# Start-up of the two-layer graph kernel: array warm-up matmuls, reordered weight and bias folding on TensorE and ScalarE, and a merged last attention pass

A Trainium2 kernel in raw Bass, reviewed for correctness before it was run.

## The reference

~~~python
import numpy as np
import jax
import jax.numpy as jnp
def _softmax(x, axis=-1):
    return jax.nn.softmax(x, axis=axis)
def _gelu(x):
    return jax.nn.gelu(x, approximate=True)
def _silu(x):
    return jax.nn.silu(x)
def _sigmoid(x):
    return jax.nn.sigmoid(x)
def _layernorm(x, axis=-1, eps=1e-05):
    m = jnp.mean(x, axis=axis, keepdims=True)
    v = jnp.var(x, axis=axis, keepdims=True)
    return (x - m) / jnp.sqrt(v + eps)
def _scatter_add(tgt, idx, src, axis=0):
    return tgt.at[idx].add(src)
def _segment_sum(src, seg, n):
    return jax.ops.segment_sum(src, seg, n)
kernel_name = 'mk_adj_resnorm_d2_adj_r2_b9aadf'
def setup_inputs(seed: int=0):
    np.random.seed(seed)
    _w = jnp.asarray
    def _rec_inputs():
        import jax
        import jax.numpy as jnp
        _gk = jax.random.key(seed)
        x = 7.22e-05 + 1 * jax.random.normal(jax.random.fold_in(_gk, 1), (16, 512, 256), jnp.float32)
        _a = jax.random.bernoulli(jax.random.fold_in(_gk, 2), 0.00390625, (16, 512, 512))
        _a = jnp.logical_or(_a, jnp.swapaxes(_a, -1, -2))
        _a = jnp.logical_or(_a, jnp.eye(512, dtype=bool))
        _af = _a.astype(jnp.float32)
        _af = _af * jax.random.uniform(jax.random.fold_in(_gk, 3), (16, 512, 512), jnp.float32, 0.05, 1)
        adj = _af
        return (x, adj)
    x, adj = _rec_inputs()
    def _L0_gnn_setup():
        import jax, jax.numpy as jnp
        import numpy as np
        key = jax.random.key(seed)
        k1, k2, k3 = jax.random.split(key, 3)
        B, N, F, D = (8, 1024, 256, 256)
        x = jax.random.normal(k1, (B, N, F), dtype=jnp.float32)
        a = jax.random.uniform(k2, (B, N, N), dtype=jnp.float32)
        kernel = jax.random.normal(k3, (F, D), dtype=jnp.float32) * (1.0 / np.sqrt(F))
        return {'x': x, 'a': a, 'kernel': kernel}
    _L0_gnn_all = _L0_gnn_setup()
    _L0_gnn_in = {k: v for k, v in _L0_gnn_all.items() if k in ('kernel',)}
    del _L0_gnn_all
    def _L1_gnn_setup():
        import jax, jax.numpy as jnp
        import numpy as np
        B, N, D = (8, 1024, 256)
        key = jax.random.key(seed)
        ks = jax.random.split(key, 8)
        scale = 0.5 / np.sqrt(D)
        x = jax.random.normal(ks[0], (B, N, D), dtype=jnp.float32)
        adj = jax.random.uniform(ks[1], (B, N, N), dtype=jnp.float32)
        Wq_w = jax.random.normal(ks[2], (D, D), dtype=jnp.float32) * scale
        Wk_w = jax.random.normal(ks[3], (D, D), dtype=jnp.float32) * scale
        Wv_w = jax.random.normal(ks[4], (D, D), dtype=jnp.float32) * scale
        Wq_b = jnp.zeros((D,), dtype=jnp.float32)
        Wk_b = jnp.zeros((D,), dtype=jnp.float32)
        Wv_b = jnp.zeros((D,), dtype=jnp.float32)
        return {'x': x, 'adj': adj, 'Wq_w': Wq_w, 'Wq_b': Wq_b, 'Wk_w': Wk_w, 'Wk_b': Wk_b, 'Wv_w': Wv_w, 'Wv_b': Wv_b}
    _L1_gnn_all = _L1_gnn_setup()
    _L1_gnn_in = {k: v for k, v in _L1_gnn_all.items() if k in ('Wq_w', 'Wq_b', 'Wk_w', 'Wk_b', 'Wv_w', 'Wv_b')}
    del _L1_gnn_all
    return {'x': x, 'adj': adj, 'L0_gnn_kernel': _L0_gnn_in['kernel'], 'L1_gnn_Wq_w': _L1_gnn_in['Wq_w'], 'L1_gnn_Wq_b': _L1_gnn_in['Wq_b'], 'L1_gnn_Wk_w': _L1_gnn_in['Wk_w'], 'L1_gnn_Wk_b': _L1_gnn_in['Wk_b'], 'L1_gnn_Wv_w': _L1_gnn_in['Wv_w'], 'L1_gnn_Wv_b': _L1_gnn_in['Wv_b']}
def reference(x, adj, L0_gnn_kernel, L1_gnn_Wq_w, L1_gnn_Wq_b, L1_gnn_Wk_w, L1_gnn_Wk_b, L1_gnn_Wv_w, L1_gnn_Wv_b):
    import jax
    import jax.numpy as jnp
    def _L0_gnn_ref(x, a, kernel):
        import jax, jax.numpy as jnp
        import numpy as np
        t = jnp.einsum('bnm,bmf->bnf', a, x)
        out = jnp.einsum('bnf,fd->bnd', t, kernel)
        out = jax.nn.relu(out)
        mask = (jnp.sum((x != 0).astype(jnp.float32), axis=-1, keepdims=True) > 0).astype(jnp.float32)
        return out * mask
    def _L1_gnn_ref(x, adj, Wq_w, Wq_b, Wk_w, Wk_b, Wv_w, Wv_b):
        import jax, jax.numpy as jnp
        import numpy as np
        B, N, D = (8, 1024, 256)
        query = jnp.einsum('bnd,od->bno', x, Wq_w) + Wq_b
        keyt = jnp.einsum('bnd,od->bno', x, Wk_w) + Wk_b
        value = jnp.einsum('bnd,od->bno', x, Wv_w) + Wv_b
        weight = jnp.einsum('bqd,bkd->bqk', query, keyt)
        weight = adj * jnp.exp(weight)
        weight = weight / jnp.sum(weight, axis=2, keepdims=True)
        return jnp.einsum('bqk,bkd->bqd', weight, value)
    x = _layernorm(x + _L0_gnn_ref(x, adj, L0_gnn_kernel), axis=-1)
    x = _layernorm(x + _L1_gnn_ref(x, adj, L1_gnn_Wq_w, L1_gnn_Wq_b, L1_gnn_Wk_w, L1_gnn_Wk_b, L1_gnn_Wv_w, L1_gnn_Wv_b), axis=-1)
    return x
_drawn_inputs = setup_inputs
def setup_inputs(seed=0):
    import zlib
    import numpy as np
    out = dict(_drawn_inputs(seed))
    spreads = {'L1_gnn_Wq_b': (0.0, 0.1), 'L1_gnn_Wk_b': (0.0, 0.1), 'L1_gnn_Wv_b': (0.0, 0.1)}
    factors = {}
    for name, (base, spread) in spreads.items():
        noise = np.random.default_rng([zlib.crc32(name.encode()), seed]).standard_normal(out[name].shape)
        drawn = base * np.exp(spread * noise) if base else spread * noise
        out[name] = jnp.asarray(drawn.astype(out[name].dtype))
    for name, factor in factors.items():
        out[name] = (out[name] * factor).astype(out[name].dtype)
    return out
~~~

## The kernel before

This version passed the check below.

~~~python
import concourse.bass as bass
from concourse import mybir
from contextlib import ExitStack
P = 128
GRAPHS = 16
NODES = 512
FEATURES = 256
BLOCKS = NODES // P
CHUNKS = FEATURES // P
HALF = NODES // 2
VCOLS = FEATURES + 2
BANK = 512
EPS = 1e-5
def build(nc, x, adj_t, w0, wq_bq, wk, wv_t, bq_rep, bk_col, bv_rep, identity, out):
    f32, f32r = mybir.dt.float32, mybir.dt.float32r
    ALU, ACT, AX = mybir.AluOpType, mybir.ActivationFunctionType, mybir.AxisListType
    with ExitStack() as ctx:
        def sbuf(name, shape, dtype=f32):
            return ctx.enter_context(nc.sbuf_tensor(name, shape, dtype))
        def sem(name):
            return ctx.enter_context(nc.semaphore(name))
        adj = sbuf("adj", [P, 2, BLOCKS, NODES])
        xin = sbuf("xin", [P, 2, BLOCKS, FEATURES])
        adj_h = sbuf("adj_h", [P, BLOCKS, NODES], f32r)
        adj_l = sbuf("adj_l", [P, BLOCKS, NODES], f32r)
        x_h = sbuf("x_h", [P, 2, BLOCKS, FEATURES], f32r)
        x_l = sbuf("x_l", [P, 2, BLOCKS, FEATURES], f32r)
        t_h = sbuf("t_h", [P, 2, CHUNKS, HALF], f32r)
        t_l = sbuf("t_l", [P, 2, CHUNKS, HALF], f32r)
        r = sbuf("r", [P, BLOCKS, FEATURES])
        x1 = sbuf("x1", [P, BLOCKS, FEATURES])
        x1b = sbuf("x1b", [P, BLOCKS, FEATURES])
        x1t_h = sbuf("x1t_h", [P, CHUNKS, NODES], f32r)
        x1t_l = sbuf("x1t_l", [P, CHUNKS, NODES], f32r)
        y_h = sbuf("y_h", [P, CHUNKS, NODES], f32r)
        y_l = sbuf("y_l", [P, CHUNKS, NODES], f32r)
        v_h = sbuf("v_h", [P, BLOCKS, VCOLS], f32r)
        v_l = sbuf("v_l", [P, BLOCKS, VCOLS], f32r)
        c_key = sbuf("c_key", [P, BLOCKS])
        expo = sbuf("expo", [P, BLOCKS, NODES])
        wgt = sbuf("wgt", [P, BLOCKS, NODES])
        wgt_h = sbuf("wgt_h", [P, BLOCKS, NODES], f32r)
        wgt_l = sbuf("wgt_l", [P, BLOCKS, NODES], f32r)
        u = sbuf("u", [P, BLOCKS, FEATURES])
        yout = sbuf("yout", [P, 2, BLOCKS, FEATURES])
        xmax = sbuf("xmax", [P, BLOCKS])
        mask = sbuf("mask", [P, BLOCKS])
        neg_half = sbuf("neg_half", [P, BLOCKS])
        stats1 = sbuf("stats1", [P, BLOCKS, 6])
        mv1 = sbuf("mv1", [P, BLOCKS, 2])
        var1 = sbuf("var1", [P, BLOCKS])
        rstd1 = sbuf("rstd1", [P, BLOCKS])
        mrstd1 = sbuf("mrstd1", [P, BLOCKS])
        shift1 = sbuf("shift1", [P, BLOCKS])
        rsum = sbuf("rsum", [P, BLOCKS])
        stats2 = sbuf("stats2", [P, BLOCKS, 6])
        mv2 = sbuf("mv2", [P, BLOCKS, 2])
        var2 = sbuf("var2", [P, BLOCKS])
        rstd2 = sbuf("rstd2", [P, BLOCKS])
        shift2 = sbuf("shift2", [P, BLOCKS])
        ident = sbuf("ident", [P, P])
        w0_f = sbuf("w0_f", [P, CHUNKS, FEATURES])
        w0_h = sbuf("w0_h", [P, CHUNKS, FEATURES], f32r)
        w0_l = sbuf("w0_l", [P, CHUNKS, FEATURES], f32r)
        wq_f = sbuf("wq_f", [P, CHUNKS, VCOLS])
        wk_f = sbuf("wk_f", [P, CHUNKS, FEATURES])
        wv_f = sbuf("wv_f", [P, CHUNKS, VCOLS])
        wv_h = sbuf("wv_h", [P, CHUNKS, VCOLS], f32r)
        wv_l = sbuf("wv_l", [P, CHUNKS, VCOLS], f32r)
        wqk_h = sbuf("wqk_h", [P, CHUNKS, FEATURES], f32r)
        wqk_l = sbuf("wqk_l", [P, CHUNKS, FEATURES], f32r)
        bqr = sbuf("bqr", [P, CHUNKS, P])
        bkc = sbuf("bkc", [P, CHUNKS])
        bv = sbuf("bv", [P, FEATURES])
        y_bias = sbuf("y_bias", [P, CHUNKS])
        bqbk = sbuf("bqbk", [P, 1])
        psum = ctx.enter_context(nc.psum_tensor("psum", [P, 8, BANK], f32))
        Y_BANK = [0, 1]
        V_BANK = 2
        S_BANK = [6, 7, 0, 1]
        T_BANK = [2, 3]
        T0_BANK = [[2, 3], [6, 7]]
        O_BANK = [4, 5]
        X1T_BANK = [4, 5]
        Q_BANK = [6, 7, 3, 2]
        FOLD_BANK = [0, 1]
        BIAS_BANK = 6
        x_in = [sem("x_in0"), sem("x_in1")]
        adj_in = [sem("adj_in0"), sem("adj_in1")]
        x0_in = [sem(f"x0_in{k}") for k in range(BLOCKS)]
        adj0_in = [sem(f"adj0_in{k}") for k in range(BLOCKS)]
        stored = [sem("stored0"), sem("stored1")]
        last_stored = [sem("last_stored0"), sem("last_stored1")]
        w0_in, wk_in, wq_in, wv_in, bv_in, id_in = (
            sem(n) for n in ("w0_in", "wk_in", "wq_in", "wv_in", "bv_in", "id_in"))
        bk_in, bqr_in = sem("bk_in"), sem("bqr_in")
        const_set, w0h_out, w0l_out = sem("const_set"), sem("w0h_out"), sem("w0l_out")
        fold_mm, bias_mm, bias_out = sem("fold_mm"), sem("bias_mm"), sem("bias_out")
        wqkh_out, wqkl_out = sem("wqkh_out"), sem("wqkl_out")
        wvc_out, wvh_out, wvl_out = sem("wvc_out"), sem("wvh_out"), sem("wvl_out")
        x0h_out, x0l_out = sem("x0h_out"), sem("x0l_out")
        xh_out, xl_out = sem("xh_out"), sem("xl_out")
        adjh_out, adjl_out = sem("adjh_out"), sem("adjl_out")
        t_mm, th_out, tl_out = sem("t_mm"), sem("th_out"), sem("tl_out")
        o_mm, r_out = sem("o_mm"), sem("r_out")
        mask_max, mask_out = sem("mask_max"), sem("mask_out")
        mv1_out, var1_out = sem("mv1_out"), sem("var1_out")
        rstd1_out, mrstd1_out = sem("rstd1_out"), sem("mrstd1_out")
        shift1_out, x1_out, x1_out_act = sem("shift1_out"), sem("x1_out"), sem("x1_out_act")
        x1b_out = sem("x1b_out")
        x1t_mm, x1th_out, x1tl_out = sem("x1t_mm"), sem("x1th_out"), sem("x1tl_out")
        y_mm, yh_out, yl_out = sem("y_mm"), sem("yh_out"), sem("yl_out")
        v_mm, vh_out, vl_out = sem("v_mm"), sem("vh_out"), sem("vl_out")
        c_out = sem("c_out")
        s_mm, exp_out = sem("s_mm"), sem("exp_out")
        wgt_out, wgth_out, wgtl_out = sem("wgt_out"), sem("wgth_out"), sem("wgtl_out")
        q_mm, rsum_out, u_out = sem("q_mm"), sem("rsum_out"), sem("u_out")
        mv2_out, var2_out, rstd2_out, shift2_out = sem("mv2_out"), sem("var2_out"), sem("rstd2_out"), sem("shift2_out")
        norm_out, norm_out_dve = sem("norm_out"), sem("norm_out_dve")
        def reach(engine, semaphore, i, m, each, nth):
            value = m * each + nth
            if isinstance(i, int):
                if i * each + value > 0:
                    engine.wait_ge(semaphore, i * each + value)
            else:
                engine.wait_ge(semaphore, i * each + value)
        def reach_dma(engine, by_parity, i, m, earlier=0):
            value = 16 * (m // 2 + 1 - earlier)
            if isinstance(i, int):
                if 8 * i + value > 0:
                    engine.wait_ge(by_parity[m % 2], 8 * i + value)
            else:
                engine.wait_ge(by_parity[m % 2], i * 8 + value)
        def exists(i, m):
            return not isinstance(i, int) or 0 <= i + m < GRAPHS
        def is_first(i, m):
            return isinstance(i, int) and i + m == 0
        def is_last(i, m):
            return isinstance(i, int) and i + m == GRAPHS - 1
        def each_turn(engine, turn):
            for b in range(-1, 2):
                turn(0, b)
            with engine.Fori(1, GRAPHS // 2 - 1) as pair:
                for m in range(2):
                    turn(pair * 2, m)
            for b in range(GRAPHS - 2, GRAPHS + 1):
                turn(0, b)
        def graph(dram, i, m):
            return dram[bass.ds(i + m, 1), :, :].rearrange("g p n -> (g p) n")
        def t_in_psum(i, m, half):
            if is_first(i, m):
                return psum[:, T0_BANK[half][0]:T0_BANK[half][0] + CHUNKS, 0:HALF]
            return psum[:, T_BANK[half], :].rearrange("p (c n) -> p c n", c=CHUNKS)
        def passes(high, low, moving_high, moving_low):
            return ((high, moving_high), (high, moving_low), (low, moving_high))
        def low_last(high, low, moving_high, moving_low):
            return ([(high, mv, c) for c in range(CHUNKS) for mv in (moving_high, moving_low)]
                    + [(low, moving_high, c) for c in range(CHUNKS)])
        block = ctx.enter_context(nc.Block())
        @block.sync
        def _(sp):
            def load_x(i, m):
                sp.dma_start(xin[:, m % 2].rearrange("p k f -> p (k f)"), graph(x, i, m)).then_inc(x_in[m % 2], 16)
            def store_pair(pair):
                cols = slice(2 * pair * FEATURES, 2 * (pair + 1) * FEATURES)
                sp.dma_start(out[GRAPHS - 1, :, cols],
                             yout[:, (GRAPHS - 1) % 2, 2 * pair:2 * pair + 2, :].rearrange("p k f -> p (k f)")
                             ).then_inc(last_stored[pair], 16)
            def load_adj(i, m):
                sp.dma_start(adj[:, m % 2].rearrange("p k n -> p (k n)"), graph(adj_t, i, m)).then_inc(adj_in[m % 2], 16)
            for k in range(BLOCKS):
                sp.dma_start(xin[:, 0, k, :], x[0, :, k * FEATURES:(k + 1) * FEATURES]).then_inc(x0_in[k], 16)
                sp.dma_start(adj[:, 0, k, :], adj_t[0, :, k * NODES:(k + 1) * NODES]).then_inc(adj0_in[k], 16)
            for tile, dram, loaded in ((w0_f, w0, w0_in), (wk_f, wk, wk_in), (wq_f, wq_bq, wq_in), (wv_f, wv_t, wv_in)):
                sp.dma_start(tile[:, :, :].rearrange("p k f -> p (k f)"), dram).then_inc(loaded, 16)
            sp.dma_start(ident[:, :], identity).then_inc(id_in, 16)
            sp.dma_start(bkc[:, :], bk_col).then_inc(bk_in, 16)
            sp.dma_start(bqr[:, :, :].rearrange("p k f -> p (k f)"), bq_rep).then_inc(bqr_in, 16)
            sp.dma_start(bv[:, :], bv_rep).then_inc(bv_in, 16)
            load_x(0, 1)
            load_adj(0, 1)
            def turn(i, m):
                if exists(i, m) and exists(i, m + 2):
                    reach(sp, r_out, i, m, 2, 2)
                    load_x(i, m + 2)
                if exists(i, m - 1):
                    if is_last(i, m - 1):
                        sp.wait_ge(norm_out, 2 * GRAPHS)
                        sp.wait_ge(norm_out_dve, 1)
                        store_pair(1)
                    else:
                        reach(sp, norm_out, i, m - 1, 2, 2)
                        sp.dma_start(graph(out, i, m - 1), yout[:, (m - 1) % 2].rearrange("p k f -> p (k f)")
                                     ).then_inc(stored[(m - 1) % 2], 16)
                if exists(i, m) and exists(i, m + 2):
                    reach(sp, wgt_out, i, m, 4, 4)
                    load_adj(i, m + 2)
                if is_last(i, m):
                    sp.wait_ge(norm_out, 2 * GRAPHS - 1)
                    store_pair(0)
            each_turn(sp, turn)
            sp.wait_ge(stored[0], 16 * GRAPHS // 2)
            sp.wait_ge(stored[1], 16 * (GRAPHS // 2 - 1))
            for pair in range(2):
                sp.wait_ge(last_stored[pair], 16)
        @block.tensor
        def _(pe):
            def fold_weights():
                pe.wait_ge(wk_in, 16)
                pe.wait_ge(wq_in, 16)
                for c in range(CHUNKS):
                    for o in range(CHUNKS):
                        last = nc.tensor.matmul(psum[:, FOLD_BANK[c], 0:VCOLS], wk_f[:, o, c * P:(c + 1) * P],
                                                wq_f[:, o, :], start=(o == 0), stop=(o == CHUNKS - 1))
                last.then_inc(fold_mm, 1)
            def fold_biases():
                pe.wait_ge(bk_in, 16)
                pe.wait_ge(bqr_in, 16)
                for c in range(CHUNKS):
                    for o in range(CHUNKS):
                        nc.tensor.matmul(psum[:, BIAS_BANK, c:c + 1], wq_f[:, o, c * P:(c + 1) * P], bkc[:, o:o + 1],
                                         start=(o == 0), stop=(o == CHUNKS - 1))
                for o in range(CHUNKS):
                    last = nc.tensor.matmul(psum[:, BIAS_BANK, CHUNKS:CHUNKS + 1], bqr[:, o, :], bkc[:, o:o + 1],
                                            start=(o == 0), stop=(o == CHUNKS - 1))
                last.then_inc(bias_mm, 1)
            def make_y(i, m):
                def add_high(fo, c):
                    for w in (wqk_h, wqk_l):
                        nc.tensor.matmul(psum[:, Y_BANK[fo], :], w[:, c, fo * P:(fo + 1) * P], x1t_h[:, c, :],
                                         start=(c == 0 and w is wqk_h), stop=False)
                def add_low(fo, c):
                    return nc.tensor.matmul(psum[:, Y_BANK[fo], :], wqk_h[:, c, fo * P:(fo + 1) * P], x1t_l[:, c, :],
                                            start=False, stop=(c == CHUNKS - 1))
                for c in range(CHUNKS):
                    reach(pe, x1th_out, i, m, 2, c + 1)
                    add_high(0, c)
                add_high(1, 0)
                for c in range(CHUNKS):
                    reach(pe, x1tl_out, i, m, 2, c + 1)
                    last = add_low(0, c)
                last.then_inc(y_mm, 1)
                add_high(1, 1)
                for c in range(CHUNKS):
                    last = add_low(1, c)
                last.then_inc(y_mm, 1)
            def make_v(i, m):
                reach(pe, u_out, i, m - 1, 4, 4)
                for k in range(BLOCKS):
                    rows = slice(k * P, (k + 1) * P)
                    for n, (st, mv, c) in enumerate(low_last(x1t_h, x1t_l, wv_h, wv_l)):
                        last = nc.tensor.matmul(psum[:, V_BANK + k, 0:VCOLS], st[:, c, rows], mv[:, c, :],
                                                start=(n == 0), stop=(n == 3 * CHUNKS - 1))
                    if k % 2:
                        last.then_inc(v_mm, 1)
            def make_scores(i, m):
                reach(pe, yh_out, i, m, 2, 2)
                reach(pe, yl_out, i, m, 2, 2)
                for k in range(BLOCKS):
                    rows = slice(k * P, (k + 1) * P)
                    for n, (st, mv, c) in enumerate(low_last(y_h, y_l, x1t_h, x1t_l)):
                        last = nc.tensor.matmul(psum[:, S_BANK[k], :], st[:, c, rows], mv[:, c, :],
                                                start=(n == 0), stop=(n == 3 * CHUNKS - 1))
                    last.then_inc(s_mm, 1)
            def add_to_t(bank, parity, half, f, k):
                nodes = slice(half * HALF, (half + 1) * HALF)
                cols = slice(f * P, (f + 1) * P)
                for n, (st, mv) in enumerate(passes(x_h, x_l, adj_h, adj_l)):
                    last = nc.tensor.matmul(bank, st[:, parity, k, cols], mv[:, k, nodes],
                                            start=(k == 0 and n == 0), stop=(k == BLOCKS - 1 and n == 2))
                return last
            def make_t(i, m):
                if is_first(i, m):
                    for k in range(BLOCKS):
                        pe.wait_ge(x0h_out, k + 1)
                        pe.wait_ge(x0l_out, k + 1)
                        pe.wait_ge(adjh_out, k + 1)
                        pe.wait_ge(adjl_out, k + 1)
                        for half in range(2):
                            for f in range(CHUNKS):
                                last = add_to_t(psum[:, T0_BANK[half][f], 0:HALF], 0, half, f, k)
                            if k == BLOCKS - 1:
                                last.then_inc(t_mm, 1)
                else:
                    reach(pe, xh_out, i, m, 1, 0)
                    reach(pe, xl_out, i, m, 1, 0)
                    reach(pe, vl_out, i, m - 1, 2, 2)
                    for half in range(2):
                        for f in range(CHUNKS):
                            for k in range(BLOCKS):
                                if half == 0 and f == 0:
                                    reach(pe, adjh_out, i, m, 4, k + 1)
                                    reach(pe, adjl_out, i, m, 4, k + 1)
                                last = add_to_t(psum[:, T_BANK[half], f * HALF:(f + 1) * HALF], m % 2, half, f, k)
                        last.then_inc(t_mm, 1)
            def make_o(i, m):
                for half in range(2):
                    reach(pe, th_out, i, m, 2, half + 1)
                    for k in range(2):
                        rows = slice(k * P, (k + 1) * P)
                        for n, (st, mv, c) in enumerate(low_last(t_h, t_l, w0_h, w0_l)):
                            if k == 0 and n == 2 * CHUNKS:
                                reach(pe, tl_out, i, m, 2, half + 1)
                            last = nc.tensor.matmul(psum[:, O_BANK[half], k * FEATURES:(k + 1) * FEATURES],
                                                    st[:, half, c, rows], mv[:, c, :],
                                                    start=(n == 0), stop=(n == 3 * CHUNKS - 1))
                    last.then_inc(o_mm, 1)
            def make_attention(i, m, queries, keys=range(BLOCKS)):
                if queries[0] == 0:
                    reach(pe, vh_out, i, m, 2, 2)
                    reach(pe, vl_out, i, m, 2, 2)
                for k in keys:
                    if queries[0] == 0:
                        reach(pe, wgth_out, i, m, 4, k + 1)
                        reach(pe, wgtl_out, i, m, 4, k + 1)
                    for q in queries:
                        for n, (st, mv) in enumerate(passes(wgt_h, wgt_l, v_h, v_l)):
                            last = nc.tensor.matmul(psum[:, Q_BANK[q], 0:VCOLS], st[:, k, q * P:(q + 1) * P], mv[:, k, :],
                                                    start=(k == 0 and n == 0), stop=(k == BLOCKS - 1 and n == 2))
                        if k == BLOCKS - 1:
                            last.then_inc(q_mm, 1)
            def make_x1t(i, m, half):
                reach(pe, x1_out, i, m, 2, half + 1)
                for k in (2 * half, 2 * half + 1):
                    if k % 2:
                        reach(pe, x1_out_act, i, m, 2, half + 1)
                    for c in range(CHUNKS):
                        last = nc.tensor.transpose(psum[:, X1T_BANK[c], k * P:(k + 1) * P],
                                                   x1[:, k, c * P:(c + 1) * P], ident[:, :])
                if half == 1:
                    last.then_inc(x1t_mm, 1)
            def turn(i, m):
                if exists(i, m):
                    if is_first(i, m):
                        pe.wait_ge(wqkh_out, 1)
                        pe.wait_ge(wqkl_out, 1)
                    make_y(i, m)
                    if is_first(i, m):
                        pe.wait_ge(wvh_out, 1)
                        pe.wait_ge(wvl_out, 1)
                    make_v(i, m)
                    make_scores(i, m)
                if exists(i, m + 1):
                    make_t(i, m + 1)
                    if is_first(i, m + 1):
                        pe.wait_ge(w0h_out, 1)
                        pe.wait_ge(w0l_out, 1)
                    make_o(i, m + 1)
                    if is_first(i, m + 1):
                        fold_weights()
                if is_last(i, m):
                    make_attention(i, m, (0, 1, 2))
                    make_attention(i, m, (3,))
                elif exists(i, m):
                    for q in range(3):
                        make_attention(i, m, (q,))
                if exists(i, m + 1):
                    if is_first(i, m + 1):
                        pe.wait_ge(id_in, 16)
                    make_x1t(i, m + 1, 0)
                    if exists(i, m):
                        make_attention(i, m, (3,), (0,))
                    make_x1t(i, m + 1, 1)
                    if exists(i, m):
                        make_attention(i, m, (3,), range(1, BLOCKS))
                    if is_first(i, m + 1):
                        fold_biases()
            each_turn(pe, turn)
        @block.scalar
        def _(act):
            flat = lambda t: t[:, :, :].rearrange("p a b -> p (a b)")
            nc.scalar.preload_act_table(ACT.Exp)
            def split_x(i, m):
                reach_dma(act, x_in, i, m, earlier=(m + 1) % 2)
                nc.scalar.activation(x_h[:, m % 2], xin[:, m % 2], ACT.Copy).then_inc(xh_out, 1)
            def split_adj(i, m, k):
                if k == 0:
                    reach_dma(act, adj_in, i, m, earlier=(m + 1) % 2)
                nc.scalar.activation(adj_h[:, k, :], adj[:, m % 2, k, :], ACT.Copy).then_inc(adjh_out, 1)
            for k in range(BLOCKS):
                act.wait_ge(x0_in[k], 16)
                nc.scalar.activation(x_h[:, 0, k], xin[:, 0, k], ACT.Copy).then_inc(x0h_out, 1)
                act.wait_ge(adj0_in[k], 16)
                nc.scalar.activation(adj_h[:, k, :], adj[:, 0, k, :], ACT.Copy).then_inc(adjh_out, 1)
            def normalise(i, m, pair):
                reach(act, shift2_out, i, m, 2, pair + 1)
                if pair == 0:
                    reach_dma(act, stored, i, m - 2)
                for k in ((3,) if is_last(i, m) and pair == 1 else (2 * pair, 2 * pair + 1)):
                    last = nc.scalar.activation(yout[:, m % 2, k, :], u[:, k, :], ACT.Identity,
                                                bias=shift2[:, k:k + 1], scale=rstd2[:, k:k + 1])
                last.then_inc(norm_out, 1)
            def turn(i, m):
                now, after = exists(i, m), exists(i, m + 1)
                if after and not is_first(i, m + 1):
                    split_adj(i, m + 1, 0)
                    split_adj(i, m + 1, 1)
                for fo in range(CHUNKS):
                    if now:
                        if is_first(i, m) and fo == 0:
                            act.wait_ge(bias_out, 1)
                        reach(act, y_mm, i, m, 2, fo + 1)
                        nc.scalar.activation(y_h[:, fo, :], psum[:, Y_BANK[fo], :], ACT.Identity,
                                             bias=y_bias[:, fo:fo + 1]).then_inc(yh_out, 1)
                    if after and not is_first(i, m + 1):
                        split_adj(i, m + 1, 2 + fo)
                if is_first(i, m + 1):
                    act.wait_ge(w0_in, 16)
                    nc.scalar.activation(flat(w0_h), flat(w0_f), ACT.Copy).then_inc(w0h_out, 1)
                if now:
                    for pair in range(2):
                        reach(act, v_mm, i, m, 2, pair + 1)
                        nc.scalar.activation(v_h[:, 2 * pair:2 * pair + 2, 0:FEATURES],
                                             psum[:, V_BANK + 2 * pair:V_BANK + 2 * pair + 2, 0:FEATURES],
                                             ACT.Copy).then_inc(vh_out, 1)
                if exists(i, m - 1) and not is_last(i, m):
                    if not is_last(i, m - 1):
                        normalise(i, m - 1, 0)
                    normalise(i, m - 1, 1)
                def split_weights(k):
                    reach(act, wgt_out, i, m, 4, k + 1)
                    nc.scalar.activation(wgt_h[:, k, :], wgt[:, k, :], ACT.Copy).then_inc(wgth_out, 1)
                if now:
                    reach(act, c_out, i, m, 1, 1)
                    for k in range(BLOCKS):
                        reach(act, s_mm, i, m, 4, k + 1)
                        nc.scalar.activation(expo[:, k, :], psum[:, S_BANK[k], :], ACT.Exp,
                                             bias=c_key[:, k:k + 1]).then_inc(exp_out, 1)
                        if k:
                            split_weights(k - 1)
                    split_weights(BLOCKS - 1)
                if after:
                    for half in range(2):
                        reach(act, t_mm, i, m + 1, 2, half + 1)
                        nc.scalar.activation(t_h[:, half], t_in_psum(i, m + 1, half), ACT.Copy).then_inc(th_out, 1)
                        if half == 0 and exists(i, m + 2):
                            split_x(i, m + 2)
                if after:
                    for half in range(2):
                        k = 2 * half + 1
                        reach(act, shift1_out, i, m + 1, 2, half + 1)
                        nc.scalar.activation(x1[:, k, :], r[:, k, :], ACT.Identity, bias=shift1[:, k:k + 1],
                                             scale=mrstd1[:, k:k + 1]).then_inc(x1_out_act, 1)
                if is_first(i, m + 1):
                    act.wait_ge(fold_mm, 1)
                    nc.scalar.activation(wqk_h[:, :, :], psum[:, 0:2, 0:FEATURES], ACT.Copy).then_inc(wqkh_out, 1)
                    act.wait_ge(wvc_out, 1)
                    nc.scalar.activation(flat(wv_h), flat(wv_f), ACT.Copy).then_inc(wvh_out, 1)
                if after:
                    reach(act, x1t_mm, i, m + 1, 1, 1)
                    for c in range(CHUNKS):
                        nc.scalar.activation(x1t_h[:, c, :], psum[:, X1T_BANK[c], :], ACT.Copy).then_inc(x1th_out, 1)
                if is_last(i, m):
                    normalise(i, m - 1, 0)
                    normalise(i, m - 1, 1)
                    normalise(i, m, 0)
            each_turn(act, turn)
        @block.vector
        def _(dve):
            flat = lambda t: t[:, :, :].rearrange("p a b -> p (a b)")
            as32 = lambda ap: ap.bitcast(f32)
            nc.vector.memset(neg_half[:, :], -0.5).then_inc(const_set, 1)
            nc.vector.memset(as32(v_h[:, :, FEATURES:FEATURES + 1]), 1.0)
            nc.vector.memset(as32(v_h[:, :, FEATURES + 1:VCOLS]), 0.0)
            nc.vector.memset(as32(v_l[:, :, FEATURES:VCOLS]), 0.0)
            def find_mask(i, m):
                if is_first(i, m):
                    for k in range(BLOCKS):
                        dve.wait_ge(x0_in[k], 16)
                else:
                    reach_dma(dve, x_in, i, m, earlier=(m + 1) % 2)
                nc.vector.tensor_reduce(xmax[:, :], xin[:, m % 2], AX.X, ALU.max,
                                        apply_absolute_value=True).then_inc(mask_max, 1)
                reach(dve, mask_max, i, m, 1, 1)
                nc.vector.tensor_scalar(mask[:, :], xmax[:, :], 0.0, None, ALU.is_gt).then_inc(mask_out, 1)
            def add_attention(i, m, queries):
                for q in queries:
                    reach(dve, q_mm, i, m, 4, q + 1)
                    nc.vector.reciprocal(rsum[:, q:q + 1], psum[:, Q_BANK[q], FEATURES:FEATURES + 1]).then_inc(rsum_out, 1)
                if queries[0] == 0:
                    reach(dve, x1b_out, i, m, 1, 1)
                for q in queries:
                    reach(dve, rsum_out, i, m, 4, q + 1)
                    nc.vector.scalar_tensor_tensor(u[:, q, :], psum[:, Q_BANK[q], 0:FEATURES], rsum[:, q:q + 1],
                                                   x1b[:, q, :], ALU.mult, ALU.add).then_inc(u_out, 1)
            def sum_statistics(i, m, queries):
                for q in queries:
                    reach(dve, u_out, i, m, 4, q + 1)
                    nc.vector.bn_stats(stats2[:, q, :], u[:, q, :])
            def find_variances(i, m, pairs):
                dve.drain()
                for pair in pairs:
                    for q in (2 * pair, 2 * pair + 1):
                        last = nc.vector.bn_aggr(mv2[:, q, :], stats2[:, q, :])
                    last.then_inc(mv2_out, 1)
                for pair in pairs:
                    blocks = slice(2 * pair, 2 * pair + 2)
                    reach(dve, mv2_out, i, m, 2, pair + 1)
                    nc.vector.tensor_scalar(var2[:, blocks], mv2[:, blocks, 1], EPS, None, ALU.add).then_inc(var2_out, 1)
            def find_shift(i, m, pair):
                blocks = slice(2 * pair, 2 * pair + 2)
                reach(dve, rstd2_out, i, m, 2, pair + 1)
                nc.vector.scalar_tensor_tensor(shift2[:, blocks], mv2[:, blocks, 0], -1.0, rstd2[:, blocks],
                                               ALU.mult, ALU.mult).then_inc(shift2_out, 1)
            def turn(i, m):
                now, after = exists(i, m), exists(i, m + 1)
                if exists(i, m - 1):
                    if is_last(i, m - 1):
                        for q in (2, 3):
                            add_attention(i, m - 1, (q,))
                            sum_statistics(i, m - 1, (q,))
                            if q == 2:
                                find_shift(i, m - 1, 0)
                        find_variances(i, m - 1, (1,))
                        find_shift(i, m - 1, 1)
                        dve.wait_ge(shift2_out, 2 * GRAPHS)
                        reach_dma(dve, stored, i, m - 3)
                        nc.vector.tensor_scalar(yout[:, (m - 1) % 2, 2, :], u[:, 2, :], rstd2[:, 2:3], shift2[:, 2:3],
                                                ALU.mult, ALU.add).then_inc(norm_out_dve, 1)
                    else:
                        add_attention(i, m - 1, (2, 3))
                        sum_statistics(i, m - 1, (0, 1))
                if is_first(i, m + 1):
                    for k in range(BLOCKS):
                        dve.wait_ge(adjh_out, k + 1)
                        nc.vector.tensor_tensor(adj_l[:, k, :], adj[:, 0, k, :], as32(adj_h[:, k, :]),
                                                ALU.subtract).then_inc(adjl_out, 1)
                for fo in range(CHUNKS):
                    if now:
                        reach(dve, yh_out, i, m, 2, fo + 1)
                        nc.vector.scalar_tensor_tensor(y_l[:, fo, :], psum[:, Y_BANK[fo], :], y_bias[:, fo:fo + 1],
                                                       as32(y_h[:, fo, :]), ALU.add, ALU.subtract).then_inc(yl_out, 1)
                    if exists(i, m - 1) and not is_last(i, m - 1):
                        if fo == 0:
                            sum_statistics(i, m - 1, (2, 3))
                        else:
                            find_variances(i, m - 1, (0, 1))
                if now:
                    for pair in range(2):
                        reach(dve, vh_out, i, m, 2, pair + 1)
                        if pair == 1:
                            nc.vector.tensor_scalar(c_key[:, :], psum[:, V_BANK:V_BANK + BLOCKS, FEATURES],
                                                    bqbk[:, 0:1], None, ALU.add).then_inc(c_out, 1)
                        nc.vector.tensor_tensor(v_l[:, 2 * pair:2 * pair + 2, 0:FEATURES],
                                                psum[:, V_BANK + 2 * pair:V_BANK + 2 * pair + 2, 0:FEATURES],
                                                as32(v_h[:, 2 * pair:2 * pair + 2, 0:FEATURES]),
                                                ALU.subtract).then_inc(vl_out, 1)
                        if exists(i, m - 1) and not is_last(i, m - 1):
                            find_shift(i, m - 1, pair)
                def split_weights(k):
                    reach(dve, wgth_out, i, m, 4, k + 1)
                    nc.vector.tensor_tensor(wgt_l[:, k, :], wgt[:, k, :], as32(wgt_h[:, k, :]),
                                            ALU.subtract).then_inc(wgtl_out, 1)
                if now:
                    for k in range(BLOCKS):
                        reach(dve, exp_out, i, m, 4, k + 1)
                        nc.vector.tensor_tensor(wgt[:, k, :], expo[:, k, :], adj[:, m % 2, k, :],
                                                ALU.mult).then_inc(wgt_out, 1)
                        if k:
                            split_weights(k - 1)
                    split_weights(BLOCKS - 1)
                if after:
                    for half in range(2):
                        reach(dve, th_out, i, m + 1, 2, half + 1)
                        nc.vector.tensor_tensor(t_l[:, half], t_in_psum(i, m + 1, half), as32(t_h[:, half]),
                                                ALU.subtract).then_inc(tl_out, 1)
                        if half == 0:
                            find_mask(i, m + 1)
                    for half in range(2):
                        blocks = slice(2 * half, 2 * half + 2)
                        reach(dve, o_mm, i, m + 1, 2, half + 1)
                        nc.vector.scalar_tensor_tensor(r[:, blocks, :].rearrange("p k f -> p (k f)"),
                                                       psum[:, O_BANK[half], :], 0.0,
                                                       xin[:, (m + 1) % 2, blocks, :].rearrange("p k f -> p (k f)"),
                                                       ALU.max, ALU.add).then_inc(r_out, 1)
                        reach(dve, r_out, i, m + 1, 2, half + 1)
                        for k in (2 * half, 2 * half + 1):
                            nc.vector.bn_stats(stats1[:, k, :], r[:, k, :])
                        dve.drain()
                        for k in (2 * half, 2 * half + 1):
                            last = nc.vector.bn_aggr(mv1[:, k, :], stats1[:, k, :])
                        last.then_inc(mv1_out, 1)
                        reach(dve, mv1_out, i, m + 1, 2, half + 1)
                        nc.vector.tensor_scalar(var1[:, blocks], mv1[:, blocks, 1], EPS, None, ALU.add).then_inc(var1_out, 1)
                    reach(dve, mask_out, i, m + 1, 1, 1)
                    reach(dve, x1b_out, i, m, 1, 1)
                    for half in range(2):
                        blocks = slice(2 * half, 2 * half + 2)
                        reach(dve, rstd1_out, i, m + 1, 2, half + 1)
                        nc.vector.tensor_tensor(mrstd1[:, blocks], rstd1[:, blocks], mask[:, blocks],
                                                ALU.mult).then_inc(mrstd1_out, 1)
                        reach(dve, mrstd1_out, i, m + 1, 2, half + 1)
                        k = 2 * half
                        nc.vector.scalar_tensor_tensor(shift1[:, k + 1:k + 2], mv1[:, k + 1, 0:1], -1.0,
                                                       mrstd1[:, k + 1:k + 2], ALU.mult, ALU.mult).then_inc(shift1_out, 1)
                        nc.vector.tensor_scalar(x1[:, k, :], r[:, k, :], mv1[:, k, 0:1], mrstd1[:, k:k + 1],
                                                ALU.subtract, ALU.mult).then_inc(x1_out, 1)
                if is_last(i, m):
                    dve.wait_ge(norm_out, 2 * (GRAPHS - 1))
                if now:
                    add_attention(i, m, (0, 1))
                if is_first(i, m + 1):
                    dve.wait_ge(wqkh_out, 1)
                    nc.vector.tensor_tensor(wqk_l[:, :, :], psum[:, 0:2, 0:FEATURES], as32(wqk_h[:, :, :]),
                                            ALU.subtract).then_inc(wqkl_out, 1)
                    dve.wait_ge(wv_in, 16)
                    nc.vector.tensor_copy(wv_f[:, :, FEATURES], psum[:, 0:2, FEATURES]).then_inc(wvc_out, 1)
                if after:
                    for c in range(CHUNKS):
                        reach(dve, x1th_out, i, m + 1, 2, c + 1)
                        nc.vector.tensor_tensor(x1t_l[:, c, :], psum[:, X1T_BANK[c], :], as32(x1t_h[:, c, :]),
                                                ALU.subtract).then_inc(x1tl_out, 1)
                if is_last(i, m):
                    sum_statistics(i, m, (0, 1))
                    find_variances(i, m, (0,))
                if is_first(i, m + 1):
                    dve.wait_ge(bias_mm, 1)
                    nc.vector.tensor_copy(bqbk[:, :], psum[:, BIAS_BANK, CHUNKS:CHUNKS + 1])
                    nc.vector.tensor_copy(y_bias[:, :], psum[:, BIAS_BANK, 0:CHUNKS]).then_inc(bias_out, 1)
            each_turn(dve, turn)
        @block.gpsimd
        def _(pool):
            flat = lambda t: t[:, :, :].rearrange("p a b -> p (a b)")
            as32 = lambda ap: ap.bitcast(f32)
            def split_x(i, m):
                reach(pool, xh_out, i, m, 1, 0)
                nc.gpsimd.tensor_tensor(x_l[:, m % 2], xin[:, m % 2], as32(x_h[:, m % 2]),
                                        ALU.subtract).then_inc(xl_out, 1)
            def split_adj(i, m, blocks):
                for k in blocks:
                    reach(pool, adjh_out, i, m, 4, k + 1)
                    nc.gpsimd.tensor_tensor(adj_l[:, k, :], adj[:, m % 2, k, :], as32(adj_h[:, k, :]),
                                            ALU.subtract).then_inc(adjl_out, 1)
            def find_deviation(i, m, pair):
                blocks = slice(2 * pair, 2 * pair + 2)
                reach(pool, var2_out, i, m, 2, pair + 1)
                nc.gpsimd.tensor_tensor(rstd2[:, blocks], var2[:, blocks], neg_half[:, blocks],
                                        ALU.pow).then_inc(rstd2_out, 1)
            for k in range(BLOCKS):
                pool.wait_ge(x0h_out, k + 1)
                nc.gpsimd.tensor_tensor(x_l[:, 0, k], xin[:, 0, k], as32(x_h[:, 0, k]), ALU.subtract).then_inc(x0l_out, 1)
            pool.wait_ge(w0h_out, 1)
            nc.gpsimd.tensor_tensor(flat(w0_l), flat(w0_f), as32(flat(w0_h)), ALU.subtract).then_inc(w0l_out, 1)
            pool.wait_ge(const_set, 1)
            def turn(i, m):
                if exists(i, m + 1) and not is_first(i, m + 1):
                    split_adj(i, m + 1, range(BLOCKS - 1))
                if exists(i, m - 1):
                    if not is_last(i, m - 1):
                        find_deviation(i, m - 1, 0)
                    find_deviation(i, m - 1, 1)
                if exists(i, m + 1) and not is_first(i, m + 1):
                    split_adj(i, m + 1, (BLOCKS - 1,))
                if exists(i, m):
                    if is_first(i, m):
                        pool.wait_ge(bv_in, 16)
                    reach(pool, x1_out, i, m, 2, 2)
                    reach(pool, x1_out_act, i, m, 2, 2)
                    nc.gpsimd.tensor_tensor(x1b[:, :, :], x1[:, :, :],
                                            bv[:, :].unsqueeze(1).to_broadcast([P, BLOCKS, FEATURES]),
                                            ALU.add).then_inc(x1b_out, 1)
                if exists(i, m + 2) and exists(i, m + 1):
                    split_x(i, m + 2)
                if exists(i, m + 1):
                    for half in range(2):
                        blocks = slice(2 * half, 2 * half + 2)
                        reach(pool, var1_out, i, m + 1, 2, half + 1)
                        nc.gpsimd.tensor_tensor(rstd1[:, blocks], var1[:, blocks], neg_half[:, blocks],
                                                ALU.pow).then_inc(rstd1_out, 1)
                if is_first(i, m + 1):
                    pool.wait_ge(wvh_out, 1)
                    nc.gpsimd.tensor_tensor(flat(wv_l), flat(wv_f), as32(flat(wv_h)), ALU.subtract).then_inc(wvl_out, 1)
                if is_last(i, m):
                    find_deviation(i, m, 0)
            each_turn(pool, turn)
def kernel(x, adj, L0_gnn_kernel, L1_gnn_Wq_w, L1_gnn_Wq_b, L1_gnn_Wk_w, L1_gnn_Wk_b, L1_gnn_Wv_w, L1_gnn_Wv_b):
    import numpy as np
    import concourse.bacc as bacc
    from concourse import mybir as mb
    from concourse.bass_utils import run_bass_kernel_spmd
    def by_partition(a):
        a = np.asarray(a)
        *lead, rows, n = a.shape
        a = a.reshape(*lead, rows // P, P, n)
        return np.ascontiguousarray(np.moveaxis(a, -3, -2).reshape(*lead, P, rows // P * n))
    wv_t = np.asarray(L1_gnn_Wv_w).T
    wv_t = np.concatenate([wv_t, np.zeros((FEATURES, VCOLS - FEATURES), wv_t.dtype)], axis=1)
    bq = np.asarray(L1_gnn_Wq_b)[:, None]
    wq_bq = np.concatenate([np.asarray(L1_gnn_Wq_w), bq, np.zeros_like(bq)], axis=1)
    ins = {
        "x": by_partition(x),
        "adj_t": by_partition(np.swapaxes(np.asarray(adj), 1, 2)),
        "w0": by_partition(L0_gnn_kernel),
        "wq_bq": by_partition(wq_bq),
        "wk": by_partition(L1_gnn_Wk_w),
        "wv_t": by_partition(wv_t),
        "bq_rep": by_partition(np.repeat(bq, P, axis=1)),
        "bk_col": by_partition(np.asarray(L1_gnn_Wk_b)[:, None]),
        "bv_rep": np.ascontiguousarray(np.repeat(np.asarray(L1_gnn_Wv_b)[None, :], P, axis=0)),
        "identity": np.eye(P, dtype=np.float32),
    }
    nc = bacc.Bacc("TRN2", target_bir_lowering=False, num_devices=1)
    args = [nc.dram_tensor(f"in_{n}", a.shape, mb.dt.from_np(a.dtype), kind="ExternalInput").ap() for n, a in ins.items()]
    out = nc.dram_tensor("out", (GRAPHS, P, BLOCKS * FEATURES), mb.dt.float32, kind="ExternalOutput").ap()
    build(nc, *args, out)
    got = run_bass_kernel_spmd(nc, [{f"in_{n}": a for n, a in ins.items()}], core_ids=[0]).results[0]["out"]
    return np.ascontiguousarray(
        got.reshape(GRAPHS, P, BLOCKS, FEATURES).transpose(0, 2, 1, 3).reshape(GRAPHS, NODES, FEATURES))
~~~

## The change

The change shortens the start and the end of the pipeline. VectorE zeroes a small tile first, and TensorE runs 26 throwaway matmuls on it so that the array clock is up when graph 0's data arrives. The bias fold, the `wqk_h` copy and graph 0's mask move earlier into idle time, and the `wv_h` copy moves behind the `x1t_h` copies so that the first `make_y` starts sooner. In the last graph all four query blocks accumulate in one sweep over the keys.

~~~diff
--- before.py
+++ after.py
@@ -10,8 +10,9 @@
 HALF = NODES // 2
 VCOLS = FEATURES + 2
 BANK = 512
 EPS = 1e-5
+WARM_UPS = 26
 def build(nc, x, adj_t, w0, wq_bq, wk, wv_t, bq_rep, bk_col, bv_rep, identity, out):
     f32, f32r = mybir.dt.float32, mybir.dt.float32r
     ALU, ACT, AX = mybir.AluOpType, mybir.ActivationFunctionType, mybir.AxisListType
     with ExitStack() as ctx:
@@ -24,8 +25,9 @@
         adj_h = sbuf("adj_h", [P, BLOCKS, NODES], f32r)
         adj_l = sbuf("adj_l", [P, BLOCKS, NODES], f32r)
         x_h = sbuf("x_h", [P, 2, BLOCKS, FEATURES], f32r)
         x_l = sbuf("x_l", [P, 2, BLOCKS, FEATURES], f32r)
+        warm = sbuf("warm", [P, HALF], f32r)
         t_h = sbuf("t_h", [P, 2, CHUNKS, HALF], f32r)
         t_l = sbuf("t_l", [P, 2, CHUNKS, HALF], f32r)
         r = sbuf("r", [P, BLOCKS, FEATURES])
         x1 = sbuf("x1", [P, BLOCKS, FEATURES])
@@ -84,8 +86,9 @@
         X1T_BANK = [4, 5]
         Q_BANK = [6, 7, 3, 2]
         FOLD_BANK = [0, 1]
         BIAS_BANK = 6
+        WARM_BANK = 5
         x_in = [sem("x_in0"), sem("x_in1")]
         adj_in = [sem("adj_in0"), sem("adj_in1")]
         x0_in = [sem(f"x0_in{k}") for k in range(BLOCKS)]
         adj0_in = [sem(f"adj0_in{k}") for k in range(BLOCKS)]
@@ -93,9 +96,9 @@
         last_stored = [sem("last_stored0"), sem("last_stored1")]
         w0_in, wk_in, wq_in, wv_in, bv_in, id_in = (
             sem(n) for n in ("w0_in", "wk_in", "wq_in", "wv_in", "bv_in", "id_in"))
         bk_in, bqr_in = sem("bk_in"), sem("bqr_in")
-        const_set, w0h_out, w0l_out = sem("const_set"), sem("w0h_out"), sem("w0l_out")
+        warm_set, const_set, w0h_out, w0l_out = sem("warm_set"), sem("const_set"), sem("w0h_out"), sem("w0l_out")
         fold_mm, bias_mm, bias_out = sem("fold_mm"), sem("bias_mm"), sem("bias_out")
         wqkh_out, wqkl_out = sem("wqkh_out"), sem("wqkl_out")
         wvc_out, wvh_out, wvl_out = sem("wvc_out"), sem("wvh_out"), sem("wvl_out")
         x0h_out, x0l_out = sem("x0h_out"), sem("x0l_out")
@@ -328,8 +331,11 @@
                         last = nc.tensor.transpose(psum[:, X1T_BANK[c], k * P:(k + 1) * P],
                                                    x1[:, k, c * P:(c + 1) * P], ident[:, :])
                 if half == 1:
                     last.then_inc(x1t_mm, 1)
+            pe.wait_ge(warm_set, 1)
+            for _ in range(WARM_UPS):
+                nc.tensor.matmul(psum[:, WARM_BANK, 0:HALF], warm[:, 0:P], warm[:, :], start=True, stop=True)
             def turn(i, m):
                 if exists(i, m):
                     if is_first(i, m):
                         pe.wait_ge(wqkh_out, 1)
@@ -347,11 +353,11 @@
                         pe.wait_ge(w0l_out, 1)
                     make_o(i, m + 1)
                     if is_first(i, m + 1):
                         fold_weights()
+                        fold_biases()
                 if is_last(i, m):
-                    make_attention(i, m, (0, 1, 2))
-                    make_attention(i, m, (3,))
+                    make_attention(i, m, range(BLOCKS))
                 elif exists(i, m):
                     for q in range(3):
                         make_attention(i, m, (q,))
                 if exists(i, m + 1):
@@ -362,10 +368,8 @@
                         make_attention(i, m, (3,), (0,))
                     make_x1t(i, m + 1, 1)
                     if exists(i, m):
                         make_attention(i, m, (3,), range(1, BLOCKS))
-                    if is_first(i, m + 1):
-                        fold_biases()
             each_turn(pe, turn)
         @block.scalar
         def _(act):
             flat = lambda t: t[:, :, :].rearrange("p a b -> p (a b)")
@@ -434,23 +438,24 @@
                         reach(act, t_mm, i, m + 1, 2, half + 1)
                         nc.scalar.activation(t_h[:, half], t_in_psum(i, m + 1, half), ACT.Copy).then_inc(th_out, 1)
                         if half == 0 and exists(i, m + 2):
                             split_x(i, m + 2)
+                if is_first(i, m + 1):
+                    act.wait_ge(fold_mm, 1)
+                    nc.scalar.activation(wqk_h[:, :, :], psum[:, 0:2, 0:FEATURES], ACT.Copy).then_inc(wqkh_out, 1)
                 if after:
                     for half in range(2):
                         k = 2 * half + 1
                         reach(act, shift1_out, i, m + 1, 2, half + 1)
                         nc.scalar.activation(x1[:, k, :], r[:, k, :], ACT.Identity, bias=shift1[:, k:k + 1],
                                              scale=mrstd1[:, k:k + 1]).then_inc(x1_out_act, 1)
-                if is_first(i, m + 1):
-                    act.wait_ge(fold_mm, 1)
-                    nc.scalar.activation(wqk_h[:, :, :], psum[:, 0:2, 0:FEATURES], ACT.Copy).then_inc(wqkh_out, 1)
-                    act.wait_ge(wvc_out, 1)
-                    nc.scalar.activation(flat(wv_h), flat(wv_f), ACT.Copy).then_inc(wvh_out, 1)
                 if after:
                     reach(act, x1t_mm, i, m + 1, 1, 1)
                     for c in range(CHUNKS):
                         nc.scalar.activation(x1t_h[:, c, :], psum[:, X1T_BANK[c], :], ACT.Copy).then_inc(x1th_out, 1)
+                if is_first(i, m + 1):
+                    act.wait_ge(wvc_out, 1)
+                    nc.scalar.activation(flat(wv_h), flat(wv_f), ACT.Copy).then_inc(wvh_out, 1)
                 if is_last(i, m):
                     normalise(i, m - 1, 0)
                     normalise(i, m - 1, 1)
                     normalise(i, m, 0)
@@ -458,8 +463,9 @@
         @block.vector
         def _(dve):
             flat = lambda t: t[:, :, :].rearrange("p a b -> p (a b)")
             as32 = lambda ap: ap.bitcast(f32)
+            nc.vector.memset(as32(warm[:, :]), 0.0).then_inc(warm_set, 1)
             nc.vector.memset(neg_half[:, :], -0.5).then_inc(const_set, 1)
             nc.vector.memset(as32(v_h[:, :, FEATURES:FEATURES + 1]), 1.0)
             nc.vector.memset(as32(v_h[:, :, FEATURES + 1:VCOLS]), 0.0)
             nc.vector.memset(as32(v_l[:, :, FEATURES:VCOLS]), 0.0)
@@ -559,13 +565,15 @@
                         if k:
                             split_weights(k - 1)
                     split_weights(BLOCKS - 1)
                 if after:
+                    if is_first(i, m + 1):
+                        find_mask(i, m + 1)
                     for half in range(2):
                         reach(dve, th_out, i, m + 1, 2, half + 1)
                         nc.vector.tensor_tensor(t_l[:, half], t_in_psum(i, m + 1, half), as32(t_h[:, half]),
                                                 ALU.subtract).then_inc(tl_out, 1)
-                        if half == 0:
+                        if half == 0 and not is_first(i, m + 1):
                             find_mask(i, m + 1)
                     for half in range(2):
                         blocks = slice(2 * half, 2 * half + 2)
                         reach(dve, o_mm, i, m + 1, 2, half + 1)
~~~

## The check

The check is the build for the chip, then a run in the instruction-level simulator with its race detector on. The run must end, and the outputs must be finite and agree with the reference within bounds. The ways it can end:

A. it passes
B. a data race: two accesses to the same memory (SBUF, PSUM or DRAM) that nothing orders, a PSUM bank conflict among them
C. a semaphore race: a wait that different increments can meet, or an increment or clear that is not ordered with a wait and can change what the wait sees
D. deadlock or hang: instructions wait on each other for ever, whether the build finds the cycle, the simulator stops, or the run times out
E. NaN or inf turns up in an output or on the way
F. wrong values: finite, but they differ from the reference by more than the check allows
G. a read of memory that was never written or still holds another tile's data, or an access out of bounds
H. the build refuses the kernel: no space, an operand or instruction that the hardware rules do not allow, or a check of the builder such as low-precision accumulation
I. the chip stops the program with an error

## The review, before the run

**Banks 0 and 1 at the start: least trusted.** `fold_weights()` writes `psum[:, FOLD_BANK[c], 0:VCOLS]`, columns 0 to 257 of banks 0 and 1. There are three readers:
- ScalarE's `wqk_h` copy, which increments `wqkh_out`.
- VectorE's `wqk_l` subtract, which increments `wqkl_out`.
- VectorE's `nc.vector.tensor_copy(wv_f[:, :, FEATURES], psum[:, 0:2, FEATURES])`, which increments `wvc_out`. It follows `wqk_l` and a wait on `wv_in`.

The next writer is `make_y(0, 0)`. Its outputs are `psum[:, Y_BANK[fo], :]`, all 512 columns of banks 0 and 1, so column 256 is included.

Before that write TensorE waits for `wqkh_out >= 1`, `wqkl_out >= 1` and `x1th_out >= 1`. The first two cover the first two readers only, because `wqkl_out` comes from the instruction before the `tensor_copy`.

In the old order ScalarE ran `act.wait_ge(wvc_out, 1)` and the `wv_h` copy before the `x1t_h` copies. `x1th_out` therefore implied that the `tensor_copy` had finished. The new order puts the `x1t_h` copies first and waits for `wvc_out` afterwards, so `x1th_out` carries only `x1t_mm`. That traces back to `x1_out >= 2`, which VectorE signals before `wqk_l`.

Other paths from `wvc_out` to TensorE:
- `wvh_out` and `wvl_out` are waited on after `make_y`.
- `x1tl_out` does follow the `tensor_copy` on VectorE. `make_y` waits for it only after `add_high(0, 0)`, `add_high(0, 1)` and `add_high(1, 0)`. These are six matmuls, and they already write both banks.

So nothing orders the read of column 256 against these writes. In time the copy probably wins: `wqk_l` plus a two-element copy, against transposes and a 512-column ScalarE copy. Values might therefore be right, but a detector that follows semaphore order should report it. The Trainium skill's "PSUM — Partial Sum Buffer" says the hardware does not arbitrate such same-bank accesses.

**Bank 6, moved `fold_biases()`.** Graph 0's second half of t sits in banks 6 and 7 (`T0_BANK`). `make_o(0, 0)` waits for `th_out >= 2` and `tl_out >= 2`, so both readers are done first. The next writer is `make_scores`, behind `yh_out`; the first `yh_out` is behind `bias_out`. Safe. The operands are covered by `wq_in`, `bk_in` and `bqr_in`.

**Warm-ups.** `warm` is set before `warm_set`, and TensorE waits for 1. Bank 5 is next written by `make_o` on the same engine, and the warm-up result is never read. The memset through an f32 view is the form already used for `v_h`. Shapes are 128 stationary and 256 moving columns, within one bank. The tile adds 1 KiB per partition to about 167 KiB. Safe.

**Deadlock.** ScalarE now waits for `fold_mm` before the odd `x1` blocks. `fold_mm` needs `make_o`, whose `th_out` is already given and whose `tl_out` follows from it, plus `w0h_out`, `w0l_out` and DMAs. `wqkh_out` precedes `wqk_l`, which precedes `wvc_out`, and VectorE's `x1t_l` needs only `x1th_out`. There is no cycle.

**Mask for graph 0.** `find_mask` still runs once per graph. `mask_max` and `mask_out` keep one increment per graph, and the first call waits for all `x0_in[k]`. Safe.

**Last attention pass.** `range(BLOCKS)` supports `queries[0]`. Banks 6, 7, 3 and 2 are distinct. The last turn has no `make_t`. The `vh_out` and `vl_out` waits free banks 2 and 3, and `wgth_out >= 1` frees banks 6 and 7 together, because ScalarE issues the `Exp` of block 1 before the `wgt_h` copy of block 0. `q_mm` still rises by four, in q order. Safe.

**Other counts and numerics.** `wvh_out`, `wqkh_out` and `bias_mm` keep one increment each. The arithmetic is unchanged.

Chances: A 8%, B 86%, C 1%, D 1%, E 0.5%, F 1.5%, G 0.5%, H 1%, I 0.5%.

Forecast: B

## The result

The version failed with a data race.

~~~text
PsumBankConflict: PSUM bank conflict (core 0): PE WRITE(psum) and the earlier DVE READ(psum) both use PSUM bank 0, partitions 0-31, and nothing orders them: the earlier instruction is DVE instruction #33 and engine PE is only synchronized with DVE instructions through #32. Two engines may not access one 2048-byte PSUM bank within the same 32-partition quadrant at the same time, reads included and whether or not their bytes overlap (here partitions 0-127 on DVE and 0-127 on PE): the bank is one single-ported RAM per partition and the hardware does not arbitrate. On trn2 the NEFF runs to completion and NRT reports TRAINIUM_NC_ERROR_TYPE_PSUM_COLLISION (NRT_EXEC_COMPLETED_WITH_ERR, code 1004), a colliding read can return corrupted data and a colliding Activation or DVE write is mostly dropped; measured for every pairing of a PE write, an Activation read or write and a DVE read or write in one block, clean across quadrants and across banks. Order the two with a semaphore wait, or put them on different banks. (neuron-cc's scheduler fences such pairs, in a pass concourse does not run; Tile serializes the accesses to each PSUM bank.)
Prior Instruction I-2041 : DVE TensorCopy wait:S[wv_in]>=16 out=[dt.float32@wv_f_set+256:[[516, 128], [258, 2]]] in=[dt.float32@psum_set+256:[[4096, 128], [512, 2]]]  update:S[wvc_out]++1
Current Instruction I-309 :  PE Matmult wait:S[x1th_out]>=1 out=[dt.float32@psum_set:[[4096, 128], [1, 512]]] in=[dt.float32r@x1t_h_set:[[1024, 128], [1, 512]], dt.float32r@wqk_h_set:[[512, 128], [1, 128]]] start_tensor_calc=True stop_tensor_calc=False tile_size=(128, 128) tile_position=(0, 0) 
~~~

## The repair

A later version passed the same check. Against the failing version:

~~~diff
--- before.py
+++ after.py
@@ -11,7 +11,7 @@
 VCOLS = FEATURES + 2
 BANK = 512
 EPS = 1e-5
-WARM_UPS = 26
+WARM_UPS = 19
 def build(nc, x, adj_t, w0, wq_bq, wk, wv_t, bq_rep, bk_col, bv_rep, identity, out):
     f32, f32r = mybir.dt.float32, mybir.dt.float32r
     ALU, ACT, AX = mybir.AluOpType, mybir.ActivationFunctionType, mybir.AxisListType
@@ -340,6 +340,7 @@
                     if is_first(i, m):
                         pe.wait_ge(wqkh_out, 1)
                         pe.wait_ge(wqkl_out, 1)
+                        pe.wait_ge(wvc_out, 1)
                     make_y(i, m)
                     if is_first(i, m):
                         pe.wait_ge(wvh_out, 1)
@@ -353,8 +354,8 @@
                         pe.wait_ge(w0l_out, 1)
                     make_o(i, m + 1)
                     if is_first(i, m + 1):
+                        fold_biases()
                         fold_weights()
-                        fold_biases()
                 if is_last(i, m):
                     make_attention(i, m, range(BLOCKS))
                 elif exists(i, m):
~~~

## Which parts matter

Each of these was run through the same check:

- only the part of the repair at lines 14 to 14 (from `WARM_UPS = 26`) of the failing version: failed with a data race, as before
- only the part of the repair at lines 343 to 343 (from `make_y(i, m)`) of the failing version: passed the check
- only the part of the repair at lines 356 to 357 (from `fold_weights()`) of the failing version: failed with a data race, as before

## Why

**The fault.** In the start-up turn, `turn(0, -1)`, `fold_weights()` puts its products in banks 0 and 1, columns 0 to 257. VectorE reads them twice. The `wqk_l` subtract reads columns 0 to 255 and increments `wqkl_out`. After it, `nc.vector.tensor_copy(wv_f[:, :, FEATURES], psum[:, 0:2, FEATURES]).then_inc(wvc_out, 1)` reads column 256 of both banks.

The next user of those banks is graph 0's `make_y`, in `turn(0, 0)`. Its first matmul is `add_high(0, 0)` with `wqk_h`, and it writes all 512 columns of bank 0. Before it TensorE waits for `wqkh_out`, `wqkl_out` and, through `reach(pe, x1th_out, i, m, 2, c + 1)`, for `x1th_out >= 1`. None of these covers the `tensor_copy`, because `wqkl_out` comes from the instruction just before it.

The numbers in the message agree. Leaving the two drains out, VectorE issues 5 memsets, 4 `adj_l` subtracts, 2 mask operations, 2 `t_l` subtracts, 2 × 6 operations from `r` to `var1`, and 2 × 3 from `mrstd1` to `x1`. That makes 31. The `wqk_l` subtract is #32 and the `tensor_copy` is #33. The tool says PE is "only synchronized with DVE instructions through #32". The two printed instructions also match: the prior one waits on `wv_in` and updates `wvc_out`, and the current one waits for `S[x1th_out]>=1` and has `start_tensor_calc=True`.

The version before the change ordered the pair without naming it. ScalarE ran `act.wait_ge(wvc_out, 1)` and the `wv_h` copy first, and only then the `x1t_h` copies that increment `x1th_out`. TensorE's wait on `x1th_out` thus implied that the `tensor_copy` had finished. The change moved the `wvc_out` wait behind the `x1t_h` copies. What `x1th_out` still carries reaches VectorE only as far as `x1_out`, which precedes `wqk_l`. `make_y` waits for `x1tl_out`, which does follow the `tensor_copy`, only after six matmuls have been issued to banks 0 and 1.

**The repair.** The added `pe.wait_ge(wvc_out, 1)` before graph 0's `make_y` removes the fault, and the run with that part alone passed. It is a cure. The increment sits on the `tensor_copy` itself, and the wait stands before every `make_y` write to either bank. It closes no cycle: the copy needs `wv_in`, `wqkh_out` and earlier VectorE work, none of it dependent on graph 0's `make_y`.

The other two parts have nothing to do with it. With `WARM_UPS = 19` alone, and with `fold_biases()` ahead of `fold_weights()` alone, the check failed with a data race as before. Neither adds an order between the `tensor_copy` and `make_y`.

Putting the `wvc_out` wait back ahead of the `x1t_h` copies on ScalarE should also restore the order, at the cost of the earlier `x1t_h` copies (not run).

**Not settled.** The message reports a missing order. It does not show that the two accesses overlapped in time or that any value came out wrong. It names bank 0 only; bank 1 has the same gap by the code.

## On a chip

It could do harm on a chip if TensorE's writes reach the bank before the copy has finished reading it: the Trainium skill's "PSUM — Partial Sum Buffer" says that two engines on one bank and quadrant at once raise a collision error and that a colliding read mostly gets wrong data. By the code, if the copy came after the matmul's write, column 256 would hold part of y, which would go into `wv_f` and on into `c_key`. No chip run is shown, so whether the gap closes in practice is unknown.

## The review in hindsight

The review was right, in both the letter and the pair of instructions. The deciding step was to list every reader of banks 0 and 1 and to match each with a wait in front of the next writer: "The first two cover the first two readers only, because `wqkl_out` comes from the instruction before the `tensor_copy`."

It then asked what had ordered the third reader before, and found the link that the move on ScalarE had cut: "The new order puts the `x1t_h` copies first and waits for `wvc_out` afterwards, so `x1th_out` carries only `x1t_mm`." It also tested the later path through `x1tl_out` and showed that six matmuls come ahead of it.

Its view that the warm-ups and the moved `fold_biases()` are safe fits the runs: the repair's changes at those two places did not help on their own, and the added wait alone passed. Its remark that the values might still be right remains open, since the check stopped at the race.

## What to carry to other kernels

When instructions on one engine are reordered, list every wait that moved and ask which other engine relied on it through a later increment. An increment passes on only the waits that stand before it, so moving a wait behind it can cut an order that no line names.

Before a PSUM bank is written again, match each of its readers, small one-column copies included, with a wait on that reader's own increment or on an increment that is itself ordered behind that reader's completion. An increment on the instruction just before a reader does not cover that reader.
